# A change to a kernel

A Trainium2 kernel in raw Bass. Each change is traced through the code before it is run; then its result is given, and at the end why.

## The inputs

From the reference program:

~~~python
kernel_name = 'mk_adaln_ffn_d1_seqx_r8_59e4d1'
~~~

The reference program's inputs, by name, type and shape:

~~~text
x: float32 [16, 128, 256]
cond_2048: float32 [16, 256]
L0_cond_ada_w: float32 [256, 1536]
L0_cond_ada_b: float32 [1536]
L0_cond_qkv_w: float32 [256, 6144]
L0_cond_qkv_b: float32 [6144]
L0_cond_out_w: float32 [2048, 256]
L0_cond_out_b: float32 [256]
L0_cond_ffn_w1: float32 [256, 1024]
L0_cond_ffn_b1: float32 [1024]
L0_cond_ffn_w2: float32 [1024, 256]
L0_cond_ffn_b2: float32 [256]
L0_ffn_attn_norm_w: float32 [256]
L0_ffn_q_w: float32 [2048, 256]
L0_ffn_k_w: float32 [512, 256]
L0_ffn_v_w: float32 [512, 256]
L0_ffn_o_w: float32 [256, 2048]
L0_ffn_q_norm_w: float32 [128]
L0_ffn_k_norm_w: float32 [128]
L0_ffn_ffn_norm_w: float32 [256]
L0_ffn_gate_w: float32 [8, 256]
L0_ffn_wg: float32 [8, 176, 256]
L0_ffn_wu: float32 [8, 176, 256]
L0_ffn_wd: float32 [8, 256, 176]
~~~

## The kernel

This version passes the check below. Parts that the changes do not touch are left out, as marked.

~~~python
import concourse.bass as bass
from concourse import mybir
from contextlib import ExitStack
F32 = mybir.dt.float32
F32R = mybir.dt.float32r
BF16 = mybir.dt.bfloat16
ALU = mybir.AluOpType
ACT = mybir.ActivationFunctionType
X = mybir.AxisListType.X
B, T, D = 16, 128, 256
P = 128
KD = D // P
# ... lines 13 to 15 left out
H, DH = 16, 128
HKV = 4
REP = H // HKV
F1 = 1024
NF = F1 // P
E, I = 8, 176
# ... lines 22 to 24 left out
KB = 1024
def program(nc, ins, out):
    ctx = ExitStack()
    with ctx:
        place = {}
        cursor = [16512]
        def sb(name, shape, dtype=F32, at=None):
            size = 4 if dtype in (F32, F32R) else 2
            for n in shape[1:]:
                size *= n
            size = -(-size // 32) * 32
            if at is None:
                at = cursor[0]
                cursor[0] += size
            place[name] = (at, at + size)
            return nc.alloc_sbuf_tensor_at(name, shape, dtype, offset=at)
# ... lines 41 to 49 left out
        ident = sb("ident", [P, P])
# ... lines 51 to 62 left out
        nmax = sb("nmax", [P, 2, GB])
        rsum = sb("rsum", [P, 2, GB])
        rinv = sb("rinv", [P, 2, GB])
        W = cursor[0]
# ... lines 67 to 73 left out
        wo_hi = sb("wo_hi", [P, H, D], F32R, at=W + 96 * KB)
        wo_lo = sb("wo_lo", [P, H, D], F32R, at=W + 112 * KB)
        wo_raw = sb("wo_raw", [P, H, D], at=W + 112 * KB)
        q1 = sb("q1", [P, 2, GT], at=WORK)
        k1 = sb("k1", [P, 2, GT], at=WORK + 4 * KB)
        v1 = sb("v1", [P, 2, GB, 2 * DH], at=WORK + 8 * KB)
        p1 = sb("p1", [P, 2, GB, T], at=WORK + 16 * KB)
        pt1 = sb("pt1", [P, GT], at=WORK + 20 * KB)
        o1_hi = sb("o1_hi", [P, 2, GT], F32R, at=WORK + 22 * KB)
        o1_lo = sb("o1_lo", [P, 2, GT], F32R, at=WORK + 26 * KB)
        ada_w = sb("ada_w", [P, KD, 6 * D], at=W + 16 * KB)
        cond_t = sb("cond_t", [P, KD, B], at=WORK + 30 * KB)
        gb1 = sb("gb1", [P, D], at=WORK + 30 * KB + 512)
        ada_bg = sb("ada_bg", [B, 2, D], at=W + 28 * KB)
        gates = sb("gates", [B, 2, D], at=W + 30 * KB)
        w1_hi = sb("w1_hi", [P, NF, KD, P], F32R, at=W + 16 * KB)
        w1_lo = sb("w1_lo", [P, NF, KD, P], F32R, at=W)
        w1_raw = sb("w1_raw", [P, NF, KD, P], at=W)
        w2_hi = sb("w2_hi", [P, NF, D], F32R, at=W + 24 * KB)
        w2_lo = sb("w2_lo", [P, NF, D], F32R, at=W + 8 * KB)
        w2_raw = sb("w2_raw", [P, NF, D], at=W + 8 * KB)
        gb2 = sb("gb2", [P, D], at=W + 114 * KB)
        hf = sb("hf", [P, 2, GT], at=WORK)
        h_hi = sb("h_hi", [P, 2, GT], F32R, at=WORK + 4 * KB)
        h_lo = sb("h_lo", [P, 2, GT], F32R, at=WORK + 8 * KB)
        wq_hi = sb("wq_hi", [P, KD, H * DH], F32R, at=W + 32 * KB)
        wq_lo = sb("wq_lo", [P, KD, H * DH], F32R, at=W + 48 * KB)
        wq_raw = sb("wq_raw", [P, KD, H * DH], at=W + 48 * KB)
        wkv_hi = sb("wkv_hi", [P, KD, 2 * HKV * DH], F32R, at=W + 64 * KB)
        wkv_lo = sb("wkv_lo", [P, KD, 2 * HKV * DH], F32R, at=W + 72 * KB)
        wkv_raw = sb("wkv_raw", [P, KD, 2 * HKV * DH], at=W + 72 * KB)
        wo2_hi = sb("wo2_hi", [P, H, D], F32R, at=W + 80 * KB)
        wo2_lo = sb("wo2_lo", [P, H, D], F32R, at=W + 96 * KB)
        wo2_raw = sb("wo2_raw", [P, H, D], at=W + 96 * KB)
        W2 = W + 112 * KB
        qr = sb("qr", [P, 2, REP * DH], at=W2)
        rb = sb("rb", [P, REP * DH], at=W2 + 4 * KB)
        sq = sb("sq", [P, REP * DH], at=W2 + 6 * KB)
        kr = sb("kr", [P, HKV * DH], at=W2 + 8 * KB)
        kb = sb("kb", [P, HKV * DH], at=W2 + 10 * KB)
        ksq = sb("ksq", [P, HKV * DH], at=W2 + 12 * KB)
        q_t = sb("q_t", [P, 2, REP * T], at=W2 + 14 * KB)
        k_t = sb("k_t", [P, 2, HKV * T], at=W2 + 18 * KB)
        v_hi = sb("v_hi", [P, 2, HKV * DH], F32R, at=W2 + 22 * KB)
        v_lo = sb("v_lo", [P, 2, HKV * DH], F32R, at=W2 + 26 * KB)
        p2 = sb("p2", [P, 2, REP, T], at=W2 + 30 * KB)
        pt_hi = sb("pt_hi", [P, REP * T], F32R, at=W2 + 34 * KB)
        pt_lo = sb("pt_lo", [P, REP * T], F32R, at=W2 + 36 * KB)
        o2_hi = sb("o2_hi", [P, REP * T], F32R, at=W2 + 38 * KB)
# ... lines 123 to 130 stand in the diff
        q_ve = sb("q_ve", [P, 2, REP], at=small + 32)
        rq = sb("rq", [P, 4, REP], at=small + 64)
        k_ms = sb("k_ms", [P, HKV], at=small + 128)
# ... lines 134 to 139 stand in the diff
        rw = sb("rw", [P, KD, E], at=W + 28 * KB)
        before = sb("before", [P, E, E], at=W + 28 * KB + 256)
        gt = sb("gt", [P, GB, E, E], at=W + 28 * KB + 512)
        eq = sb("eq", [P, GB, E, E], at=W + 29 * KB + 512)
        probs = sb("probs", [P, B, E], at=W2 + 47 * KB)
        pick = sb("pick", [P, GB, E], at=W + 30 * KB + 640)
        r4 = sb("r4", [P, 4, GB], at=W + 30 * KB + 768)
        comb = sb("comb", [P, B, E], at=W + 31 * KB)
        lt = sb("lt", [E, GT], at=place["gate"][0])
        wu_hi = sb("wu_hi", [P, NR, KD, P], F32R, at=W + 32 * KB)
        wu_lo = sb("wu_lo", [P, NR, KD, P], F32R, at=W + 65 * KB)
        wu_raw = sb("wu_raw", [P, NR, KD, P], at=W + 65 * KB)
        wd_hi = sb("wd_hi", [P, NR, D], F32R, at=W + 54 * KB)
        wd_lo = sb("wd_lo", [P, NR, D], F32R, at=W + 43 * KB)
        wd_raw = sb("wd_raw", [P, NR, D], at=W + 43 * KB)
        sg = sb("sg", [P, 2, GT], at=W2)
        em = sb("em", [P, 2, GT], at=W2 + 4 * KB)
        e_hi = sb("e_hi", [P, 2, GT], F32R, at=W2 + 8 * KB)
        e_lo = sb("e_lo", [P, 2, GT], F32R, at=W2 + 12 * KB)
        x0 = sb("x0", [P, GB, D], at=W2 + 16 * KB)
        y = sb("y", [P, GB, D], at=W2 + 20 * KB)
        ct = [sb(f"ct{r}", [E, GT], at=W2 + (42 if r == 0 else 22 + 2 * r) * KB) for r in range(NG)]
        cw = [sb(f"cw{i}", [P, GT], at=W + (76 + 2 * i if i < 2 else 18 + 2 * i if i < 5 else 70 + 2 * i) * KB)
              for i in range(NR)]
        bank = [ctx.enter_context(nc.psum_tensor(f"bank{i}", [P, 512], F32)) for i in range(8)]
        ct_dram = nc.dram_tensor("combination_scratch", (NG, E, GT), F32).ap()
        gates_dram = nc.dram_tensor("gates_scratch", (B, 2, D), F32).ap()
        d_x = [sem(f"d_x{g}") for g in range(NG)]
        d_first, d_small = sem("d_first"), sem("d_small")
        d_ada1, d_ada2 = sem("d_ada1"), sem("d_ada2")
        d_pair = [sem(f"d_pair{c}") for c in range(H // 2)]
        d_gout = sem("d_gout")
        d_gate = sem("d_gate")
        d_wq, d_wkv, d_oproj, d_rope = sem("d_wq"), sem("d_wkv"), sem("d_oproj"), sem("d_rope")
        d_wg, d_wu, d_wd, d_rw, d_xin = sem("d_wg"), sem("d_wu"), sem("d_wd"), sem("d_rw"), sem("d_xin")
        d_w1, d_w2, d_b2 = sem("d_w1"), sem("d_w2"), sem("d_b2")
        d_out = sem("d_out")
        consts, ada_p, ada_s, bq_s = sem("consts"), sem("ada_p"), sem("ada_s"), sem("bq_s")
        w_hi1, w_lo1 = sem("w_hi1"), sem("w_lo1")
        w_lo1p = sem("w_lo1p")
        def lo1(c, i):
            return (w_lo1p, 3 * c + i + 1) if c < 2 else (w_lo1, 3 * (c - 2) + i + 1)
        w_hi2, w_lo2 = sem("w_hi2"), sem("w_lo2")
        n_bn, n_st, n_ve, n_rs, n_xn, n_tp, n_ev = (
            sem(f"n_{x}") for x in ("bn", "st", "ve", "rs", "xn", "tp", "ev"))
        n_m2 = sem("n_m2")
        c_hi, c_lo = sem("c_hi"), sem("c_lo")
        a_qp, a_kp, a_vp, a_sp, a_tp, a_pvp, a_op = (
            sem(f"a_{x}") for x in ("qp", "kp", "vp", "sp", "tp", "pvp", "op"))
        a_q, a_k, a_v, a_mx, a_ex, a_ri, a_pn, a_pt, a_oh, a_ol = (
# ... lines 190 to 193 left out
        w_hi3, w_lo3, g_tab, g_mask = sem("w_hi3"), sem("w_lo3"), sem("g_tab"), sem("g_mask")
        g_kp, g_vp, g_qp, g_tp, g_qtp, g_op, g_pvp, g_ktp, g_sp = (
            sem(f"g_{x}") for x in ("kp", "vp", "qp", "tp", "qtp", "op", "pvp", "ktp", "sp"))
        g_ex, g_ksq, g_sq, g_ph, g_vh, g_qt, g_oh, g_kt = (
            sem(f"g_{x}") for x in ("ex", "ksq", "sq", "ph", "vh", "qt", "oh", "kt"))
        g_x, g_mx, g_nb, g_kb, g_qb, g_ks, g_kr, g_pl, g_ss, g_ri, g_vl, g_ol = (
            sem(f"g_{x}") for x in ("x", "mx", "nb", "kb", "qb", "ks", "kr", "pl", "ss", "ri", "vl", "ol"))
        g_ka, g_rk, g_kv, g_qr, g_rq, g_qv, g_pn = (
            sem(f"g_{x}") for x in ("ka", "rk", "kv", "qr", "rq", "qv", "pn"))
# ... lines 203 to 221 left out
        class Step:
# ... lines 223 to 228 left out
            def live(self, k):
                return self.had(k) and self.u - k < 4 * GB
            def had(self, k):
                return self.u >= k or not self.first
# ... lines 233 to 256 left out
        def span(t, k, g, b0=0, nb=GB):
            return t[:, k, bass.ds((g * GB + b0) * T, nb * T)]
# ... lines 259 to 261 left out
        def _(sp):
# ... lines 263 to 321 left out
            def load_weights(g, i):
                for e, first, end in segments(i):
                    sp.dma_start(cw[i][first:end].unsqueeze(1),
# ... lines 325 to 356 left out
        def _(pool):
            nc.gpsimd.memset(neg_half[:], -0.5).then_inc(consts, 1)
            nc.gpsimd.memset(ident[:], 0.0).then_inc(consts, 1)
            nc.gpsimd.memset(eps[:], EPS).then_inc(consts, 1)
            pool.wait_ge(consts, 3)
            nc.gpsimd.affine_select(out=ident[:], in_=ident[:], compare_op=ALU.not_equal, fill=1.0, base=0,
                                    pattern=[[-1, P]], channel_multiplier=1).then_inc(consts, 1)
            def norm(n, rms=False):
                pool.wait_ge(n_st, n + 1)
                nc.gpsimd.tensor_tensor(vare[:], mv[:, :, 1], eps[:, 0:GB], ALU.add).then_inc(n_ve, 1)
                if rms:
                    nc.gpsimd.tensor_tensor(mean2[:], mv[:, :, 0], mv[:, :, 0], ALU.mult).then_inc(n_m2, 1)
                    pool.wait_ge(n_m2, 2 * (n - 2 * NG) + 1)
                    pool.wait_ge(n_ve, n + 1)
                    nc.gpsimd.tensor_tensor(vare[:], vare[:], mean2[:], ALU.add).then_inc(n_m2, 1)
# ... lines 372 to 379 left out
            def residual_bias(r, g, gb):
                pool.wait_ge(d_gate, 16 * (r + 1))
                for b in range(GB):
                    nc.gpsimd.tensor_tensor(gb[:], gate[:, b], obias[:], ALU.mult).then_inc(r_gb, 1)
                    xs = xres[:, bass.ds(g * GB + b, 1), :].rearrange("p a d -> p (a d)")
                    pool.wait_ge(r_gb, GB * r + b + 1)
                    nc.gpsimd.tensor_tensor(xs, xs, gb[:], ALU.add).then_inc(r_b, 1)
                    if b < GB - 1:
                        pool.wait_ge(r_b, GB * r + b + 1)
            def normalise(n, h):
                pool.wait_ge(a_ri, n + 1)
                nc.gpsimd.tensor_tensor(p1[:, h % 2], p1[:, h % 2],
                                        rinv[:, h % 2].unsqueeze(2).broadcast_to([P, GB, T]),
                                        ALU.mult).then_inc(a_pn, 1)
# ... lines 394 to 412 left out
            nc.gpsimd.memset(mask_f[:], 0.0).then_inc(g_mask, 1)
            pool.wait_ge(g_mask, 1)
            nc.gpsimd.affine_select(out=mask_f[:], in_=mask_f[:], compare_op=ALU.is_ge, fill=-1e30, base=0,
# ... lines 416 to 427 left out
            def step(s):
                n, new_seq = s.n, s.new() and s.kv == 0
                if new_seq:
                    pool.wait_ge(g_kb, s.seq + 1)
                    nc.gpsimd.tensor_tensor(kr[:], kr[:], kb[:], ALU.add).then_inc(g_ka, 1)
                if s.new():
                    pool.wait_ge(g_qb, n + 1)
                    nc.gpsimd.tensor_tensor(qr[:, s.u % 2], qr[:, s.u % 2], rb[:], ALU.add).then_inc(g_qr, 1)
                if s.live(3):
                    pool.wait_ge(g_ri, n - 2)
                    nc.gpsimd.tensor_tensor(p2[:, (s.u - 3) % 2], p2[:, (s.u - 3) % 2],
                                            rinv[:, (s.u - 3) % 2].unsqueeze(2).broadcast_to([P, REP, T]),
                                            ALU.mult).then_inc(g_pn, 1)
                if s.new():
                    pool.wait_ge(g_ss, n + 1)
                    if s.had(2):
                        pool.wait_ge(g_rq, n - 1)
                    nc.gpsimd.tensor_tensor(q_ve[:, s.u % 2], q_ms[:, s.u % 2], eps[:, 0:REP], ALU.add).then_inc(g_qv, 1)
                    pool.wait_ge(g_qv, n + 1)
                    if s.had(4):
                        pool.wait_ge(g_ex, n - 3)
                    nc.gpsimd.tensor_tensor(rq[:, s.u % 4], q_ve[:, s.u % 2], neg_half[:, 0:REP], ALU.pow).then_inc(g_rq, 1)
                if new_seq:
                    pool.wait_ge(g_ks, s.seq + 1)
                    if s.had(4):
                        pool.wait_ge(g_rk, s.seq)
                    nc.gpsimd.tensor_tensor(k_ve[:], k_ms[:], eps[:, 0:HKV], ALU.add).then_inc(g_kv, 1)
# ... lines 455 to 463 left out
        def _(act):
# ... lines 465 to 467 left out
            def router_exp(r):
                act.wait_ge(t_v0, 2 * r + 2)
                of_group = probs[:, bass.ds(r * GB, GB), :]
                nc.scalar.activation(of_group, of_group, ACT.Exp).then_inc(t_ex, 1)
# ... lines 472 to 485 left out
            nc.scalar.activation(bqkv[:, 0], bqkv[:, 0], ACT.Copy, scale=SCALE).then_inc(bq_s, 1)
            split_pair(0)
            def exps(n, h):
# ... lines 489 to 491 left out
                for b in range(GB):
                    last = nc.scalar.activation(p1[:, h % 2, b], bank[3][:, b * T:(b + 1) * T], ACT.Exp,
                                                bias=nmax[:, h % 2, b:b + 1], accum_out=rsum[:, h % 2, b:b + 1])
# ... lines 495 to 501 left out
            def attention1(g, first):
                for h in range(H):
# ... lines 504 to 514 left out
                    nc.scalar.activation(q1[:, h % 2], bank[0][:], ACT.Identity, scale=SCALE,
# ... lines 516 to 562 left out
                for f in range(NF):
                    m = g * NF + f
                    if f == 0 and not first:
                        act.wait_ge(n_ev, 2 * (NG + g + 1))
                        act.wait_ge(f_up, m)
                        cur(NG + g, g)
                    if f == 1 and first:
                        o_hi(n - 1, H - 1)
                    if f >= 1 or not first:
                        h_round(m - 1, (f - 1) % NF, first)
                    act.wait_ge(f_up, m + 1)
                    if f == 0 and first:
                        act.wait_ge(a_sp, n)
                    if f >= 2 or not first:
                        act.wait_ge(f_l, m - 1)
                    nc.scalar.activation(hf[:, f % 2], bank[f % 2][:], ACT.Gelu, bias=b1[:, f:f + 1]).then_inc(f_g, 1)
                    if f == 1 and first:
                        split2(1, 1)
                    if f == 4 and not first:
                        split_out(g - 1)
                    if f == 6:
                        if first:
                            act.wait_ge(a_op, n)
                        split3(g)
            ffn1(0, True)
            with act.Fori(1, NG) as g:
                ffn1(g, False)
            def gate_silu(n, i):
                act.wait_ge(m_gp, n + 1)
                nc.scalar.activation(sg[:, i % 2], bank[i % 2][:], ACT.Silu).then_inc(m_sg, 1)
            def combination_out(r):
                act.wait_ge(t_ctp, r + 1)
                nc.scalar.activation(ct[r][:], bank[4][0:E, :], ACT.Copy).then_inc(t_ct, 1)
                act.wait_ge(t_ct, r + 1)
                act.dma_start(ct_dram[r], ct[r][:]).then_inc(d_ct[r], 16)
            def step(s):
                n, new_seq = s.n, s.new() and s.kv == 0
                if s.u == 0:
                    act.wait_ge(n_ev, 2 * (2 * NG + s.g + 1))
                    if s.first:
                        act.wait_ge(f_up, NG * NF)
                        act.wait_ge(c_lo, KD * 2 * NG)
                    else:
                        act.wait_ge(g_qp, n)
                    cur(2 * NG + s.g, s.g)
                    if s.first:
                        h_round(NG * NF - 1, NF - 1, False)
                if s.live(3):
                    act.wait_ge(g_nb, n - 2)
# ... lines 612 to 618 stand in the diff
                    last.then_inc(g_ex, 1)
                if new_seq:
                    act.wait_ge(g_kb, s.seq + 1)
                    if s.had(4):
                        act.wait_ge(g_ks, s.seq)
                    nc.scalar.activation(ksq[:], bank[1][:], ACT.Square, scale=SCALE).then_inc(g_ksq, 1)
                if s.new():
                    act.wait_ge(g_qb, n + 1)
                    if s.had(1):
                        act.wait_ge(g_ss, n)
                    nc.scalar.activation(sq[:], bank[0][:], ACT.Square, scale=SCALE).then_inc(g_sq, 1)
                if s.u == 13 and not s.first:
                    router_exp(s.g - 1)
                if s.live(5):
                    act.wait_ge(g_pvp, n - 4)
                    if s.had(6):
                        act.wait_ge(g_op, n - 5)
                    nc.scalar.activation(o2_hi[:], bank[6][:], ACT.Copy).then_inc(g_oh, 1)
                if s.live(1):
                    act.wait_ge(g_qtp, n)
                    if s.had(3):
                        act.wait_ge(g_sp, n - 2)
                    nc.scalar.activation(q_t[:, (s.u - 1) % 2], bank[4][:], ACT.Copy).then_inc(g_qt, 1)
                if s.u == 11 and not s.first:
                    logits_copy(s.g - 1, bank[2])
                if s.live(4):
                    act.wait_ge(g_tp, n - 3)
                    if s.had(5):
                        act.wait_ge(g_pvp, n - 4)
                    nc.scalar.activation(pt_hi[:], bank[5][:], ACT.Copy).then_inc(g_ph, 1)
                if new_seq:
                    act.wait_ge(g_vp, s.seq + 1)
                    if s.first and s.u == 0:
                        act.wait_ge(f_dp, NG * NF)
                    if s.had(8):
                        act.wait_ge(g_pvp, 4 * (s.seq - 1))
                    nc.scalar.activation(v_hi[:, s.b % 2], bank[2][:], ACT.Copy).then_inc(g_vh, 1)
                if s.new() and s.kv == 1:
                    act.wait_ge(g_ktp, s.seq + 1)
                    if s.had(8):
                        act.wait_ge(g_sp, 4 * (s.seq - 1))
                    nc.scalar.activation(k_t[:, s.b % 2], bank[1][:], ACT.Copy).then_inc(g_kt, 1)
                if s.first and s.u == 3:
                    split_out(NG - 1)
                if s.first and s.u >= WG_STEP:
                    act.wait_ge(d_wg, 16)
                    nc.scalar.activation(wg_hi[:, s.u - WG_STEP], wg_raw[:, s.u - WG_STEP], ACT.Copy).then_inc(w_hi4, 1)
                if s.u == 4 * GB + 1:
                    act.wait_ge(n_ev, 2 * (3 * NG + 1))
# ... lines 668 to 709 left out
        def _(dve):
# ... lines 711 to 718 left out
            def norm_apply(n, g):
                dve.wait_ge(n_rs, n + 1)
                for b in range(GB):
                    last = nc.vector.tensor_scalar(xn[:, b], xres[:, bass.ds(g * GB + b, 1), :].rearrange("p a d -> p (a d)"),
                                                   mv[:, b, 0:1], rstd[:, b:b + 1], ALU.subtract, ALU.mult)
                last.then_inc(n_xn, 1)
            def norm_apply_rms(n, g):
                dve.wait_ge(n_rs, n + 1)
                for b in range(GB):
                    last = nc.vector.tensor_scalar(xn[:, b], xres[:, bass.ds(g * GB + b, 1), :].rearrange("p a d -> p (a d)"),
                                                   rstd[:, b:b + 1], None, ALU.mult)
                last.then_inc(n_xn, 1)
            def norm_weight(n, g, k, kind, src):
                dve.wait_ge(n_tp, 2 * n + k + 1)
                nc.vector.tensor_scalar(span(act_t, k, g), src[:], norm_w[:, kind, k:k + 1], None,
                                        ALU.mult).then_inc(n_ev, 1)
            def norm_ada(n, g, k, kind, src):
                dve.wait_ge(n_tp, 2 * n + k + 1)
                for b in range(GB):
                    last = nc.vector.tensor_scalar(span(act_t, k, g, b, 1), src[:, b * T:(b + 1) * T],
                                                   ada_t[:, 2 * kind + 1, k, bass.ds(g * GB + b, 1)],
                                                   ada_t[:, 2 * kind, k, bass.ds(g * GB + b, 1)], ALU.mult, ALU.add)
                last.then_inc(n_ev, 1)
            def routing_part(r, part, src=None):
                p = probs[:, bass.ds(r * GB, GB), :]
                wide = [P, GB, E]
                if part == 0:
                    lg = src[:, 0:GB * E].rearrange("p (b e) -> p b e", b=GB)
                    dve.wait_ge(t_ltp, r + 1)
                    nc.vector.tensor_reduce(r4[:, 0], lg, X, ALU.max).then_inc(t_v0, 1)
                    dve.wait_ge(t_v0, 2 * r + 1)
                    nc.vector.tensor_tensor(p, lg, r4[:, 0].unsqueeze(2).broadcast_to(wide), ALU.subtract).then_inc(t_v0, 1)
# ... lines 751 to 757 left out
                if part == 1:
                    dve.wait_ge(t_ex, r + 1)
                    inc(nc.vector.tensor_reduce(r4[:, 1], p, X, ALU.add))
# ... lines 761 to 763 left out
                    inc(nc.vector.tensor_tensor(p, p, r4[:, 2].unsqueeze(2).broadcast_to(wide), ALU.mult))
                    after()
                    pj = p.unsqueeze(2).broadcast_to([P, GB, E, E])
                    pe_ = p.unsqueeze(3).broadcast_to([P, GB, E, E])
                    nc.vector.tensor_tensor(gt[:], pj, pe_, ALU.is_gt)
                    inc(nc.vector.tensor_tensor(eq[:], pj, pe_, ALU.is_equal))
                if part == 2:
                    after()
                    inc(nc.vector.tensor_tensor(eq[:].rearrange("p b e j -> p b (e j)"), eq[:].rearrange("p b e j -> p b (e j)"),
                                                before[:].rearrange("p e j -> p (e j)").unsqueeze(1)
                                                .broadcast_to([P, GB, E * E]), ALU.mult))
                    after()
                    inc(nc.vector.tensor_tensor(gt[:], gt[:], eq[:], ALU.add))
                    after()
                    inc(nc.vector.tensor_reduce(pick[:], gt[:], X, ALU.add))
                if part == 3:
                    picked = comb[:, bass.ds(r * GB, GB), :]
                    after()
                    inc(nc.vector.scalar_tensor_tensor(out=p, in0=pick[:], scalar=2.0, in1=p,
                                                       op0=ALU.is_lt, op1=ALU.mult))
                    after()
                    inc(nc.vector.tensor_reduce(r4[:, 3], p, X, ALU.add))
                    after()
                    inc(nc.vector.tensor_scalar(r4[:, 0], r4[:, 3], 1e-9, None, ALU.add))
# ... lines 788 to 791 left out
                    nc.vector.tensor_tensor(picked, p, r4[:, 1].unsqueeze(2).broadcast_to(wide),
                                            ALU.mult).then_inc(t_cb, 1)
# ... lines 794 to 798 left out
            def residual_scale(r, j):
                dve.wait_ge(r_b, GB * (r + 1))
                nc.vector.tensor_tensor(gate[:, 2 * j:2 * j + 2], bank[6 + j][:].rearrange("p (b d) -> p b d", b=2),
                                        gate[:, 2 * j:2 * j + 2], ALU.mult).then_inc(r_mul, 1)
            def residual_add(r, g):
                for j in range(2):
                    xs = xres[:, bass.ds(g * GB + 2 * j, 2), :]
                    dve.wait_ge(r_mul, 2 * r + j + 1)
                    nc.vector.tensor_tensor(xs, xs, gate[:, 2 * j:2 * j + 2], ALU.add).then_inc(r_x, 1)
            def ada_vectors(chunks):
                for i, c in chunks:
                    for k in range(KD):
                        nc.vector.tensor_scalar(ada_t[:, i, k], bank[7][:, (i * KD + k) * B:(i * KD + k + 1) * B],
                                                ada_bt[:, c * KD + k:c * KD + k + 1], float(i % 2),
                                                ALU.add, ALU.add).then_inc(ada_s, 1)
# ... lines 814 to 828 left out
            def row_max(n, h):
                dve.wait_ge(a_sp, n + 1)
                nc.vector.tensor_reduce(nmax[:, h % 2], bank[3][:].rearrange("p (b s) -> p b s", b=GB), X, ALU.max,
                                        negate=True).then_inc(a_mx, 1)
# ... lines 833 to 840 left out
            def o_lo(n, h):
                dve.wait_ge(a_oh, n + 1)
                nc.vector.scalar_tensor_tensor(out=o1_lo[:, h % 2], in0=bank[5][:], scalar=bqkv[:, 2, h:h + 1],
                                               in1=o1_hi[:, h % 2].bitcast(F32), op0=ALU.add,
                                               op1=ALU.subtract).then_inc(a_ol, 1)
            def attention1(g, first):
                for h in range(H):
# ... lines 848 to 873 left out
                    nc.vector.tensor_scalar(k1[:, h % 2], bank[1][:], bqkv[:, 1, h:h + 1], None, ALU.add).then_inc(a_k, 1)
                    if first and h == 2:
# ... lines 876 to 878 left out
                        nc.vector.tensor_tensor(gates[:], bank[6][0:B, :].rearrange("b (c d) -> b c d", c=2), ada_bg[:],
                                                ALU.add).then_inc(ada_s, 1)
# ... lines 881 to 919 left out
            split2(0, 1)
            p_t(n - 1)
            split2(1, 0)
            o_lo(n - 1, H - 1)
            def h_rest(m, f, first):
                dve.wait_ge(f_h, m + 1)
                if f >= 2 or not first:
                    dve.wait_ge(f_dp, m - 1)
                elif f == 0:
                    dve.wait_ge(a_pvp, n - 2)
                nc.vector.tensor_tensor(h_lo[:, f % 2], hf[:, f % 2], h_hi[:, f % 2].bitcast(F32),
                                        ALU.subtract).then_inc(f_l, 1)
            def ffn1(g, first):
                done = NG - 1 if first else g - 1
                for f in range(NF):
                    m = g * NF + f
                    if f == 0 and not first:
                        cur_rest(NG + g, g)
                    if f == 4:
                        dve.wait_ge(n_bn, 2 * NG + g)
                    if f == 2:
                        if first:
                            dve.wait_ge(a_op, n)
                        else:
                            dve.wait_ge(f_dp, m - 2)
                        residual_scale(NG + g - 1, 0)
                        residual_scale(NG + g - 1, 1)
                    if f >= 1 or not first:
                        h_rest(m - 1, (f - 1) % NF, first)
                    if f == 1 and first:
                        split2(1, 1)
                    if f == 2:
                        residual_add(NG + g - 1, done)
                        dve.wait_ge(r_x, 2 * (NG + g))
                    if f == 4:
                        norm_sums()
                        if not first:
                            split_out(g - 1)
                    if f == 3:
                        norm_stats(done)
                    if f == 5 and first:
                        norm_apply(2 * NG - 1, done)
                    if f == 5 and not first:
                        norm_apply_rms(2 * NG + g - 1, done)
                    if f == 6:
                        split3(g)
                        if first:
                            dve.wait_ge(d_rope, 32)
                            for i in range(4):
                                nc.vector.scalar_tensor_tensor(out=rope[:, i], in0=rope[:, i], scalar=SCALE if i < 2 else 1.0,
# ... lines 970 to 978 stand in the diff
                                norm_ada(2 * NG - 1, done, k, 1, bank[2 + k])
                            else:
                                norm_weight(2 * NG + g - 1, done, k, 0, bank[2 + k])
# ... lines 982 to 988 stand in the diff
                    dve.wait_ge(sem_, value)
                nc.vector.tensor_tensor(out_cos.rearrange("p (h d) -> p h d", d=DH), heads,
                                        rope[:, table].unsqueeze(1).broadcast_to([P, 4, DH]), ALU.mult)
                for sem_, value in sin_free:
                    dve.wait_ge(sem_, value)
                nc.vector.tensor_tensor(out_sin.rearrange("p (h c d) -> p h c d", c=2, d=DH // 2),
                                        src.rearrange("p (h c d) -> p h c d", c=2, d=DH // 2)[:, :, ::-1, :],
                                        rope[:, table + 1].rearrange("p (c d) -> p c d", c=2).unsqueeze(1)
                                        .broadcast_to([P, 4, 2, DH // 2]), ALU.mult).then_inc(done, 1)
            def step(s):
                n, new_seq, prev = s.n, s.new() and s.kv == 0, 3 * NG + s.g - 1
                done = NG - 1 if s.first else s.g - 1
                if s.u == 0:
                    cur_rest(2 * NG + s.g, s.g)
                if s.first and s.u == 0:
                    dve.wait_ge(r_b, GB * 2 * NG)
                    h_rest(NG * NF - 1, NF - 1, False)
                if s.first and s.u == 2:
                    dve.wait_ge(f_dp, NG * NF)
                    residual_scale(2 * NG - 1, 0)
                    residual_scale(2 * NG - 1, 1)
                if s.first and s.u == 5:
                    residual_add(2 * NG - 1, NG - 1)
                if s.first and s.u == 14:
                    dve.wait_ge(m_sel, 2)
                if s.u == 7:
                    if s.first:
                        dve.wait_ge(r_x, 4 * NG)
# ... lines 1017 to 1028 stand in the diff
                if new_seq:
                    free = [(g_ktp, s.seq)] if s.had(4) else []
                    rotate(kr[:], kb[:], bank[1][:], 2, [(g_kp, s.seq + 1)] + free, free, g_kb)
                if s.u == 7:
                    dve.wait_ge(n_bn, prev + 1)
                if s.new() and s.kv == 1:
                    dve.wait_ge(g_rk, s.seq + 1)
                    dve.wait_ge(g_ka, s.seq + 1)
                    kh = kr[:].rearrange("p (h d) -> p h d", d=DH)
                    nc.vector.tensor_tensor(kh, kh, rk[:].unsqueeze(2).broadcast_to([P, HKV, DH]),
                                            ALU.mult).then_inc(g_kr, 1)
                if s.u == 12 and not s.first:
                    routing_part(s.g - 1, 0, bank[2])
                if s.new():
                    rotate(qr[:, s.u % 2], rb[:], bank[0][:], 0,
                           [(g_qp, n + 1)] + ([(g_qtp, n - 1)] if s.had(2) else []),
                           [(g_qr, n)] if s.had(1) else [], g_qb)
                if s.live(3):
                    dve.wait_ge(g_ex, n - 2)
                    nc.vector.reciprocal(rinv[:, (s.u - 3) % 2], rsum[:, (s.u - 3) % 2]).then_inc(g_ri, 1)
                if s.u == 7:
                    norm_sums()
                if new_seq:
                    dve.wait_ge(g_ksq, s.seq + 1)
                    nc.vector.tensor_reduce(k_ms[:], ksq[:].rearrange("p (h d) -> p h d", d=DH), X,
                                            ALU.add).then_inc(g_ks, 1)
                if s.new():
                    dve.wait_ge(g_sq, n + 1)
                    if s.had(2):
                        dve.wait_ge(g_rq, n - 1)
                    nc.vector.tensor_reduce(q_ms[:, s.u % 2], sq[:].rearrange("p (h d) -> p h d", d=DH), X,
                                            ALU.add).then_inc(g_ss, 1)
                if s.live(5):
                    dve.wait_ge(g_oh, n - 4)
                    nc.vector.tensor_tensor(o2_lo[:], bank[6][:], o2_hi[:].bitcast(F32), ALU.subtract).then_inc(g_ol, 1)
                if s.kv == 1 and s.had(9):
                    dve.wait_ge(g_op, 4 * (s.seq - 1))
                    xs = xres[:, bass.ds(s.seq - 2, 1), :].rearrange("p a d -> p (a d)")
                    nc.vector.tensor_tensor(xs, xs, bank[7][:, 0:D], ALU.add).then_inc(g_x, 1)
                if s.live(4):
                    dve.wait_ge(g_ph, n - 3)
                    nc.vector.tensor_tensor(pt_lo[:], bank[5][:], pt_hi[:].bitcast(F32), ALU.subtract).then_inc(g_pl, 1)
                if new_seq:
                    dve.wait_ge(g_vh, s.seq + 1)
                    nc.vector.tensor_tensor(v_lo[:, s.b % 2], bank[2][:], v_hi[:, s.b % 2].bitcast(F32),
                                            ALU.subtract).then_inc(g_vl, 1)
                if s.u == 9:
                    norm_apply_rms(prev, done)
                if s.u == 10:
                    for k in range(KD):
# ... lines 1079 to 1104 left out
            def experts(g, first):
                last_norm = 4 * NG - 1
                for i in range(NR):
# ... lines 1108 to 1115 left out
                    nc.vector.tensor_tensor(sg[:, i % 2], sg[:, i % 2], bank[2 + i % 2][:], ALU.mult).then_inc(m_su, 1)
# ... lines 1117 to 1122 left out
                    nc.vector.tensor_tensor(em[:, i % 2], sg[:, i % 2], cw[i][:], ALU.mult).then_inc(m_em, 1)
# ... lines 1124 to 1143 left out
            def result(g):
# ... lines 1145 to 1147 left out
                for j in range(2):
                    nc.vector.tensor_tensor(y[:, 2 * j:2 * j + 2], bank[6 + j][:].rearrange("p (b d) -> p b d", b=2),
                                            xres[:, bass.ds(g * GB + 2 * j, 2), :], ALU.add).then_inc(m_y, 1)
            def result_input(g):
                dve.wait_ge(d_xin, 16 * (g + 1))
                dve.wait_ge(m_y, 4 * g + 2)
                for j in range(2):
                    nc.vector.tensor_tensor(y[:, 2 * j:2 * j + 2], y[:, 2 * j:2 * j + 2], x0[:, 2 * j:2 * j + 2],
                                            ALU.add).then_inc(m_y, 1)
# ... lines 1157 to 1163 left out
        def _(pe):
            def norm_transposes(n, k, dst):
                for b in range(GB):
                    last = pe.transpose(dst[:, b * T:(b + 1) * T], xn[:, b, k * P:(k + 1) * P], ident[:])
# ... lines 1168 to 1202 left out
            def p_transposes(n, h):
# ... lines 1204 to 1206 left out
                for b in range(GB):
                    last = pe.transpose(bank[4][:, b * T:(b + 1) * T], p1[:, h % 2, b], ident[:])
# ... lines 1209 to 1219 left out
            def down(banks, lhs_hi, lhs_lo, rhs_hi, rhs_lo, first, last_one):
                for b in range(GB):
                    bs = slice(b * T, (b + 1) * T)
                    for i, (l, r) in enumerate(split_products(lhs_hi[:, bs], lhs_lo[:, bs], rhs_hi, rhs_lo)):
                        last = pe.matmul(bank[banks[b // 2]][:, b % 2 * D:b % 2 * D + D], l, r,
                                         start=(first and b % 2 == 0 and i == 0), stop=(last_one and i == 2),
                                         skip_group_check=True)
# ... lines 1227 to 1365 left out
            def router_transposes(r, dst):
                for b in range(GB):
                    last = pe.transpose(dst[:, b * E:(b + 1) * E], lt[:, b * T:(b + 1) * T], ident[0:E, 0:E])
                last.then_inc(t_ltp, 1)
            def combination_transposes(g):
                pe.wait_ge(t_cb, g + 1)
                for b in range(GB):
                    last = pe.transpose(bank[4][0:E, b * T:(b + 1) * T], comb[:, g * GB + b, :], ident[:])
# ... lines 1374 to 1386 left out
            def step(s):
                n, new_seq = s.n, s.new() and s.kv == 0
                def keys_queries():
                    if new_seq:
                        if s.had(4):
# ... lines 1392 to 1396 left out
                    if s.new():
                        if s.had(1):
# ... lines 1399 to 1402 left out
                        token_product(bank[0][:], s.b, wq_hi, wq_lo,
                                      slice(s.kv * REP * DH, (s.kv + 1) * REP * DH)).then_inc(g_qp, 1)
                    if s.u == 12 and not s.first:
                        router_transposes(s.g - 1, bank[2])
                def output_product():
# ... lines 1408 to 1413 left out
                    if kv == 0 and s.had(10):
                        pe.wait_ge(g_x, s.seq - 1)
                    for j in range(REP):
                        js = slice(j * T, (j + 1) * T)
                        for i, (l, r) in enumerate(split_products(o2_hi[:, js], o2_lo[:, js],
                                                                  wo2_hi[:, kv * REP + j], wo2_lo[:, kv * REP + j])):
                            last = pe.matmul(bank[7][:, 0:D], l, r, start=(kv == 0 and j == 0 and i == 0),
                                             stop=(kv == HKV - 1 and j == REP - 1 and i == 2))
                    last.then_inc(g_op, 1)
                def values():
                    if not new_seq:
                        return
                    if s.had(4):
# ... lines 1427 to 1430 left out
                def weighted_values():
# ... lines 1432 to 1436 left out
                    if s.had(6):
# ... lines 1438 to 1445 left out
                    output_product()
                    weighted_values()
                    keys_queries()
                    values()
                else:
                    if s.u == 0:
                        ffn_down(NG * NF - 2, NF - 2)
                        pe.wait_ge(w_lo3, 8)
                        pe.wait_ge(f_g, NG * NF)
                        pe.wait_ge(n_ev, 2 * (3 * NG - 1))
                    keys_queries()
                    output_product()
                    if s.u == 12:
                        weighted_values()
                        values()
                    else:
                        values()
                        if s.first and s.u == 0:
                            ffn_down(NG * NF - 1, NF - 1)
                        weighted_values()
                if s.u == 11 and not s.first:
                    router_product(s.g - 1, bank[2])
                if s.live(1):
                    pe.wait_ge(g_qr, n)
                    if s.had(2):
                        pe.wait_ge(g_qt, n - 1)
                    for j in range(REP):
                        last = pe.transpose(bank[4][:, j * T:(j + 1) * T],
                                            qr[:, (s.u - 1) % 2, j * DH:(j + 1) * DH], ident[:])
                    last.then_inc(g_qtp, 1)
                if s.live(4):
                    pe.wait_ge(g_pn, n - 3)
                    if s.had(5):
                        pe.wait_ge(g_pl, n - 4)
                    for j in range(REP):
                        last = pe.transpose(bank[5][:, j * T:(j + 1) * T], p2[:, (s.u - 4) % 2, j], ident[:])
                    last.then_inc(g_tp, 1)
                if s.new() and s.kv == 1:
                    pe.wait_ge(g_kr, s.seq + 1)
                    for j in range(HKV):
                        last = pe.transpose(bank[1][:, j * T:(j + 1) * T], kr[:, j * DH:(j + 1) * DH], ident[:])
                    last.then_inc(g_ktp, 1)
                if s.u == 10:
                    pe.wait_ge(n_xn, 3 * NG + s.g)
                    pe.wait_ge(g_kt, s.g * GB + 3)
                    pe.wait_ge(g_vl, s.g * GB + 3)
                    for k in range(KD):
                        norm_transposes(3 * NG + s.g - 1, k, bank[1 + k])
                if s.live(2):
                    kv, slot = (s.u - 2) % HKV, (s.u - 2) // HKV % 2
# ... lines 1496 to 1507 stand in the diff
                    combination_transposes(0)
                    pe.wait_ge(w_lo4, NR)
                    pe.wait_ge(g_qb, NG * 4 * GB)
                    pe.wait_ge(g_sq, NG * 4 * GB)
                    inner_product(0, 0, 0, True, 3 * NG)
                if s.u == 4 * GB + 3:
                    pe.wait_ge(g_vl, B)
                    inner_product(0, 0, 1, True)
                if s.u == 4 * GB + 4:
                    pe.wait_ge(g_kt, B)
                    inner_product(0, 1, 0, True)
                if s.u == 4 * GB + 5:
                    pe.wait_ge(g_ex, NG * 4 * GB)
                    inner_product(0, 1, 1, True)
            attention2(pe, step)
            def expert_down(n, i):
                pe.wait_ge(m_l, n + 1)
                down((6, 7), e_hi[:, i % 2], e_lo[:, i % 2], wd_hi[:, i], wd_lo[:, i], i == 0, i == NR - 1).then_inc(m_dp, 1)
            def experts(g, first):
                for i in range(NR):
                    n = g * NR + i
                    if i == 0:
                        if first:
                            pe.wait_ge(g_pl, NG * 4 * GB)
                            pe.wait_ge(g_ol, NG * 4 * GB)
                            pe.wait_ge(g_x, B)
                        else:
                            expert_down(n - 2, NR - 2)
                    if i >= 2 or not first:
                        inner_product(g, i, 0, first, 3 * NG + g if i == 0 else None)
                        inner_product(g, i, 1, first)
                    if first and i >= 2 and (i - 2) % 4 == 0:
                        pe.wait_ge(w_lo4, NR + 3 + (i - 2) // 4 + 1)
                    if i == 3 and not first:
                        pe.wait_ge(m_y, 4 * g - 2)
                        expert_down(n - 3, 0)
                    if i >= (2 if first else 3) or (i == 1 and not first):
                        expert_down(n - 2, (i - 2) % NR)
                    if first and i in (5, 8, 10):
                        r = (5, 8, 10).index(i) + 1
                        pe.wait_ge(t_ct, r)
                        combination_transposes(r)
                    if first and i in (3, 4):
                        if i == 3:
                            pe.wait_ge(n_xn, 4 * NG)
                        else:
                            pe.wait_ge(n_ev, 2 * 4 * NG - 1)
                        norm_transposes(4 * NG - 1, i - 3, bank[5])
                    if first and i == 5:
                        router_product(NG - 1, bank[5])
# ... lines 1558 to 1567 left out
def layout(a):
# ... lines 1569 to 1577 left out
    return {
# ... lines 1579 to 1582 left out
        "ada_bg": np.broadcast_to(a["L0_cond_ada_b"].reshape(6, D)[[2, 5]], (B, 2, D)),
# ... lines 1584 to 1617 left out
~~~

## The check

Each version is built for the chip and then run in the instruction-level simulator with its race detector on. The run must end, and the outputs must be finite and agree with the reference within bounds. A version can fail by a data race, a semaphore race, a deadlock, NaN or inf, wrong values, a read of memory that it has not written, or a refusal by the build. The simulator fills memory that was never written with NaN and refuses most reads of bytes that still belong to an earlier tile.

## Change 1, to the kernel above

~~~diff
--- before.py
+++ after.py
@@ -123,8 +123,7 @@
         o2_lo = sb("o2_lo", [P, REP * T], F32R, at=W2 + 40 * KB)
         rope = sb("rope", [P, 4, DH], at=W2 + 42 * KB)
         cos_sin = sb("cos_sin", [P, 2, DH], at=W2 + 44 * KB)
-        mask = sb("mask", [P, REP * T], BF16, at=W2 + 45 * KB)
-        ident_b = sb("ident_b", [P, P], BF16, at=W2 + 46 * KB)
+        sm = sb("sm", [P, 2, REP, T], at=W + 22 * KB)
         mask_f = sb("mask_f", [P, T], at=W2 + 46 * KB + 256)
         small = W2 + 46 * KB + 768
         q_ms = sb("q_ms", [P, 2, REP], at=small)
@@ -134,6 +133,7 @@
         k_ve = sb("k_ve", [P, HKV], at=small + 160)
         rk = sb("rk", [P, HKV], at=small + 192)
         nb = sb("nb", [P, 2, REP], at=small + 224)
+        nrq = sb("nrq", [P, REP], at=W + 26 * KB)
         wg_hi = sb("wg_hi", [P, NR, KD, P], F32R, at=W)
         wg_lo = sb("wg_lo", [P, NR, KD, P], F32R, at=W + 11 * KB)
         wg_raw = sb("wg_raw", [P, NR, KD, P], at=W + 11 * KB)
@@ -612,7 +612,7 @@
                     if s.had(5):
                         act.wait_ge(g_tp, n - 4)
                     for j in range(REP):
-                        last = nc.scalar.activation(p2[:, (s.u - 3) % 2, j], bank[3][:, j * T:(j + 1) * T], ACT.Exp,
+                        last = nc.scalar.activation(p2[:, (s.u - 3) % 2, j], sm[:, (s.u - 3) % 2, j], ACT.Exp,
                                                     scale=rq[:, (s.u - 3) % 4, j:j + 1],
                                                     bias=nb[:, (s.u - 3) % 2, j:j + 1],
                                                     accum_out=rsum[:, (s.u - 3) % 2, j:j + 1])
@@ -970,9 +970,6 @@
                                                                in1=cos_sin[:, i % 2], op0=ALU.mult,
                                                                op1=ALU.mult).then_inc(g_tab, 1)
                             dve.wait_ge(g_mask, 2)
-                            nc.vector.tensor_copy(mask[:].rearrange("p (j s) -> p j s", j=REP),
-                                                  mask_f[:].unsqueeze(1).broadcast_to([P, REP, T])).then_inc(g_tab, 1)
-                            nc.vector.tensor_copy(ident_b[:], ident[:]).then_inc(g_tab, 1)
                     if f == 7:
                         for k in range(KD):
                             if first:
@@ -982,7 +979,7 @@
             ffn1(0, True)
             with dve.Fori(1, NG) as g:
                 ffn1(g, False)
-            dve.wait_ge(g_tab, 6)
+            dve.wait_ge(g_tab, 4)
             def rotate(out_cos, out_sin, src, table, cos_free, sin_free, done):
                 heads = src.rearrange("p (h d) -> p h d", d=DH)
                 for sem_, value in cos_free:
@@ -1017,12 +1014,19 @@
                     else:
                         dve.wait_ge(g_x, GB * s.g)
                 if s.live(3):
+                    if s.had(5):
+                        dve.wait_ge(g_ex, n - 4)
+                    dve.wait_ge(g_rq, n - 2)
+                    nc.vector.tensor_scalar(nrq[:, 0:REP // 2], rq[:, (s.u - 3) % 4, 0:REP // 2], -1.0, None, ALU.mult)
                     dve.wait_ge(g_sp, n - 2)
-                    nc.vector.tensor_reduce(nmax[:, (s.u - 3) % 2], bank[3][:].rearrange("p (j s) -> p j s", j=REP), X,
-                                            ALU.max, negate=True).then_inc(g_mx, 1)
-                    dve.wait_ge(g_rq, n - 2)
+                    nc.vector.tensor_scalar(nrq[:, REP // 2:REP], rq[:, (s.u - 3) % 4, REP // 2:REP], -1.0, None, ALU.mult)
+                    for j in range(REP):
+                        last = nc.vector.tensor_tensor_reduce(
+                            out=sm[:, (s.u - 3) % 2, j], in0=bank[3][:, j * T:(j + 1) * T], in1=mask_f[:], scale=1.0,
+                            scalar=-3.0e38, op0=ALU.add, op1=ALU.max, accum_out=nmax[:, (s.u - 3) % 2, j:j + 1])
+                    last.then_inc(g_mx, 1)
                     dve.wait_ge(g_mx, n - 2)
-                    nc.vector.tensor_tensor(nb[:, (s.u - 3) % 2], nmax[:, (s.u - 3) % 2], rq[:, (s.u - 3) % 4],
+                    nc.vector.tensor_tensor(nb[:, (s.u - 3) % 2], nmax[:, (s.u - 3) % 2], nrq[:],
                                             ALU.mult).then_inc(g_nb, 1)
                 if s.u == 7:
                     norm_stats(done)
@@ -1496,12 +1500,11 @@
                     pe.wait_ge(g_qt, n - 1)
                     pe.wait_ge(g_kt, s.g * GB + (s.u - 2) // HKV + 1)
                     if s.had(3):
-                        pe.wait_ge(g_ex, n - 2)
-                    pe.matmul(bank[3][:], ident_b[:], mask[:], start=True, stop=False, skip_group_check=True)
+                        pe.wait_ge(g_mx, n - 2)
                     for j in range(REP):
                         js = slice(j * T, (j + 1) * T)
                         last = pe.matmul(bank[3][:, js], q_t[:, s.u % 2, js], k_t[:, slot, kv * T:(kv + 1) * T],
-                                         start=False, stop=(j == REP - 1), skip_group_check=True)
+                                         start=True, stop=True)
                     last.then_inc(g_sp, 1)
                 if s.u == 4 * GB + 2:
                     pe.wait_ge(g_qt, NG * 4 * GB)
~~~

### Trace

1. The hunks in order.
 - Buffers: `mask` and `ident_b` go. `sm` [P,2,4,128] fp32 arrives at W+22 KB.
 - `nrq` [P,4] arrives at W+26 KB.
 - ACT: Exp reads `sm` instead of `bank[3]`.
 - DVE ffn1: the two copies that made `mask` and `ident_b`, each with a `g_tab` increment, go.
 - The `g_tab` wait changes from 6 to 4.
 - DVE step: a `g_ex` wait is added and the `g_rq` wait moves up. Two `nrq` writes and four `tensor_tensor_reduce` replace the reduce, and `nb` uses `nrq`.
 - PE step: the wait on `g_ex` becomes one on `g_mx`. The mask matmul goes, and the four score matmuls take start=True, stop=True.

2. Bytes of `sm` and `nrq`. `sm` is 2*4*128*4 = 4096 bytes, so W+22 to W+26 KB; `nrq` takes 32 bytes after it. Printed tenants there are `ada_w` (16 to 28), `w1_hi` (16 to 24), `w2_hi` (24 to 32) and `cw[2..4]` (22, 24, 26). `wg_lo` is 11 KB from W+11 and ends exactly at W+22. `rw` begins at W+28.

3. Is `w2_hi` dead at the first `nrq` write? That write is at u=3, before the `g_sp` wait. The last ffn_down is PE work of step 0. DVE at u=2 in the first group executes `dve.wait_ge(f_dp, NG * NF)`, so every ffn_down is complete. `w1_hi` is older: its up products precede the gelu that fed those down products.

4. Can a `cw[2..4]` load land while `sm` or `nrq` is alive? The last Exp is at u=18 (u-3=15). The load reads `ct_dram`, written by combination_out(0), which waits for `t_ctp` from PE's combination_transposes(0) at u=18. On ACT, Exp stands near the top of the step, so a combination_out at u=18 or later follows it, and `t_ct` means ACT has completed that far. Exp itself waited `g_nb`, which follows the `nrq` read. The ACT call and the SP waits are left out. The printed producer at u=18 agrees with a safe order, and nothing printed contradicts it.

5. Does `mask_f` now live long enough? It used to die after the copy in ffn1; now it is read until u=18. It takes W2+46 KB+256 to W2+46 KB+768, exactly where `small` begins. `cos_sin` ends at W2+45 KB, `probs` starts at W2+47 KB, and `ct[0]` takes W2+42 to 44. `gb1`, at WORK+30.5 KB, could overlap depending on the unseen WORK, but `gb2` exists for the later residual biases at W2+2 KB. Those calls are left out. First read: Pool writes it and `dve.wait_ge(g_mask, 2)` is kept on DVE.

6. `g_tab`. The stt loop runs i=0..3 with one increment each, total 4; the old 6 was 4+2. The wait of 4 is met by exactly these. No other printed wait uses `g_tab`.

7. Numbers of the `bank[3]` handshake, with n the running step. PE n=2 writes scores 0, no wait, `g_sp`=1. DVE n=3 waits `g_sp`>=1 and gives `g_mx`=1. PE n=3 waits `g_mx`>=1, then writes scores 1, `g_sp`=2. At n=10, PE waits `g_mx`>=8, and DVE at step 10 handles item 7, its eighth. At the last score write, u=17, the wait is for item 14. ACT no longer touches the bank, so the DVE read is the only one to protect, and `last.then_inc(g_mx, 1)` follows all four reads. At u=21 inner_product still waits for all `g_ex`, which implies all `g_mx`.

8. Does PE lose an order it used elsewhere? Old `g_ex` n-2 also gave PE the end of ACT's step n-1. `g_mx` n-2 gives all DVE work of step n-1, which itself waited `g_sq`, `g_oh`, `g_ph` and `g_vh` of that step. ACT's `k_t` copy after them has its own `g_kt` wait. At u=11, router_product overwrites bank[2]; PE at u=10 waits `g_vl`, which follows `g_vh`. The logits copy at ACT step 11 comes after that step's Exp, so the old wait never covered it either.

9. Slots. `sm[(u-3)%2]` at step n was last read by Exp of item n-5; that makes `g_ex` n-4, the value waited. At n=5 the value is 1: right. The same wait covers `nb`. `nrq` is single: its reader at step n-1 fed `g_nb`, and DVE's reciprocal at n-1 waited `g_ex` n-3, which follows it. `rq[u%4]` is rewritten by Pool at step n+1 after `g_ex` n-2, which follows both `nrq` reads of that slot.

10. Is `nrq` read too early? Its two writes carry no increment, but four DVE instructions follow and `dve.wait_ge(g_mx, n - 2)` waits for the last one. The Trainium skill's VectorE page says a semaphore or one intervening DVE op removes the stale read, and its PSUM page says the queue is strict FIFO. Together the halves 0:2 and 2:4 cover all four columns. `nmax` accumulator outputs are covered by the same wait.

11. Could the earlier waits close a cycle? `g_rq` n-2 comes from Pool step n-3, which needs DVE's `g_ss` of n-3 and `g_ex` n-6. `g_ex` n-4 comes from ACT step n-2. Both lie in earlier steps. PE's new wait is a prerequisite of its old one, so that loop is looser.

12. Values. Old: nb = (-max)*rq. New: max*(-rq), the same. Exp takes `sm`*rq+nb, with `sm` = score + mask, the same sum the identity matmul produced. The seed -3.0e38 is finite in fp32 and below -1e30. The layout is query on the partition, key along the free axis, as `mask_f` was broadcast over j.

13. Matmul flags. Each of the four writes its own 128 columns and accumulates across no other. The Trainium skill's PSUM page says `first_mm` clears bits, not data, so earlier columns survive the next start. Each group closes with stop=True, so dropping skip_group_check leaves no open group.

14. Legality. `tensor_tensor_reduce` has one PSUM input and one SBUF input, within the limit of one tensor input from PSUM; output and accumulator are fp32 SBUF, all starting at partition 0. The call's exact argument meaning is not confirmed by the printed code; the names fit (in0 + in1)*1 with a max.

15. Weighing. No printed line leads to a failure. The riskiest new access is `sm`/`nrq` over `w2_hi` and under `cw[2..4]`; the front is closed by `dve.wait_ge(f_dp, NG * NF)`, the back by the chain from combination_transposes(0) at u=18. The remaining doubts are the unseen placement of combination_out and the builder's view of the new instruction. The forecast is a pass.

Verdict before the run: it passes the check (chance of passing: 79 in 100).

### Result

The version passed the check. It also gave the right result on a Trainium2 chip.

## Why change 1 passed

A near version failed with a data race:

~~~text
RaceCondition: Single-core race (core 0)
READ(nrq_138) without proper synchronization with prior op WRITE(nrq_138) which is DVE instruction #662, but this READ is only synchronized with DVE instructions through #660.
Prior Instruction I-4159 : DVE TensorCopy wait:S[g_rq]>=1 out=[dt.float32@nrq_138_set:[[4, 128], [1, 4]]] in=[dt.float32@rq_133_set:[[16, 128], [1, 4]]] 
[cut]
~~~

From that version to this one:

~~~diff
--- before.py
+++ after.py
@@ -1018,7 +1018,7 @@
                         dve.wait_ge(g_ex, n - 4)
                     dve.wait_ge(g_rq, n - 2)
-                    nc.vector.tensor_copy(nrq[:], rq[:, (s.u - 3) % 4])
+                    nc.vector.tensor_scalar(nrq[:, 0:REP // 2], rq[:, (s.u - 3) % 4, 0:REP // 2], -1.0, None, ALU.mult)
                     dve.wait_ge(g_sp, n - 2)
-                    nc.vector.tensor_scalar(nrq[:], nrq[:], -1.0, None, ALU.mult)
+                    nc.vector.tensor_scalar(nrq[:, REP // 2:REP], rq[:, (s.u - 3) % 4, REP // 2:REP], -1.0, None, ALU.mult)
                     for j in range(REP):
                         last = nc.vector.tensor_tensor_reduce(
~~~

The version holds because no DVE instruction reads `nrq` until a semaphore covers both of its writes. Each half is computed straight from `rq`: `nrq[:, 0:REP // 2]` before `dve.wait_ge(g_sp, n - 2)` and `nrq[:, REP // 2:REP]` after it. The two writes touch disjoint columns, so neither depends on the other. The only reader, the `nb` product, stands after `dve.wait_ge(g_mx, n - 2)`, and that count is raised by the last of the four `tensor_tensor_reduce`, which come after both writes on the same queue.

The near version wrote `nrq` with `tensor_copy` and then ran `tensor_scalar(nrq[:], nrq[:], -1.0, ...)`. Between them stood only `dve.wait_ge(g_sp, n - 2)`, a count raised by PE, which says nothing of the copy's completion. The message names the copy as the prior write, DVE instruction #662, and says the read is synchronized only through #660. The reader is not named; it is likely the in-place `tensor_scalar`, since the `nb` product has the `g_mx` wait.

The deciding rule comes from the message and the VectorE page: queue order does not make a same-engine read-after-write safe. That page measured stale reads of a just-written tile with nothing between. The near version on a chip: not run.

The trace in hindsight. The forecast was right. Step 10 decided it: the `g_mx` wait covers both `nrq` writes. It also leaned on "one intervening DVE op", which the page states for silicon; the wait alone closes the case. In step 5, `gb2` is at W+114 KB, which is W2+2 KB, as stated; the possible overlap of `gb1` with `mask_f` stayed open there, because WORK is left out. Steps 4 and 5 rested on left-out lines: the calls of combination_out, the SP waits, and the residual-bias calls. The result settles those doubts, and the doubt in step 14 about the argument meaning of `tensor_tensor_reduce`, for the simulator and for the chip's result.

To carry over. When a change adds a scratch tile written and read on VectorE, check that between the two stands an explicit drain, or a wait on a semaphore raised by that write or by a later VectorE compute instruction, directly or through another engine that waited for it; a wait on another engine's count that does not follow from such a wait does not order the pair.
